# A change to a kernel

A Trainium2 kernel in raw Bass. Each change is traced through the code before it is run; then its result is given, and at the end why.

## The inputs

The reference program's inputs, by name, type and shape:

~~~text
x: float32 [12500, 256]
src: int32 [212500]
dst: int32 [212500]
edge_weight: float32 [212500]
L0_ffn_gamma: float32 [256]
L0_ffn_beta: float32 [256]
L0_ffn_Wr: float32 [256, 8]
L0_ffn_br: float32 [8]
L0_ffn_W1: float32 [8, 256, 512]
L0_ffn_b1: float32 [8, 512]
L0_ffn_W2: float32 [8, 512, 256]
L0_ffn_b2: float32 [8, 256]
~~~

## The kernel

This version passes the check below. Parts that the changes do not touch are left out, as marked.

~~~python
import numpy as np
import concourse.bass as bass
from concourse import mybir
from contextlib import ExitStack
F32 = mybir.dt.float32
F32R = mybir.dt.float32r
BF16 = mybir.dt.bfloat16
I32 = mybir.dt.int32
U32 = mybir.dt.uint32
ALU = mybir.AluOpType
ACT = mybir.ActivationFunctionType
AX = mybir.AxisListType
P = 128
N, D = 12500, 256
NEDGE = 212500
E, H = 8, 512
EPS = 1e-5
KD, KH = D // P, H // P
EROWS, ECOLS = 125, NEDGE // 125
EBLK = -(-ECOLS // P)
ELAST = ECOLS - (EBLK - 1) * P
EPARTS = ((0, 112), (112, EROWS))
EHALF = ((0, 7 * P), (7 * P, ECOLS))
HALF = 2
EARLY = 1
ROW0 = 9
PICK = 8
ROUNDS = -(-EBLK * EROWS // PICK)
G = 7
TILES = -(-N // P)
GROUPS = TILES // G
PARTS = ((0, 4), (4, G))
PAIRS = [(s, min(s + 2, G)) for s in range(0, G, 2)]
NP = len(PAIRS)
LAST = N - (TILES - 1) * P
PAIR = 2 * P
NPAIR = (2 * N - E) // PAIR + E
CAP = (TILES + 2) * P
SPARE = 2
TABLE = NPAIR + 7
SLOTS = E * CAP + SPARE * P
META = 4
ROW = D + META
OUT_ROWS = N + PAIR
SB = 4
PIECES = E * KD
ZB = 2
MB = 4
YB = 4
UN = 4
RZ = 3
TAIL = UN + NPAIR % UN
def wait_from(engine, sem, value):
    if not isinstance(value, int) or value > 0:
        engine.wait_ge(sem, value)
def used(g, q):
    return NP * g + max(q - 1, 0)
def wait_apart(engine, sem, value, apart):
    engine.wait_ge(sem, value)
    engine.sem_inc(apart, 1)
X_STEPS = 26
STATS_STEPS = 26
ROUTE_STEPS = 16
PLACE_STEPS = 10
def experts(nc, engine, tile_expert, i):
    _, numbers = nc.values_load_multi_w_load_instructions(
        tile_expert[0:1, bass.ds(UN * i, 8)], engines=(engine.engine,), min_val=0, max_val=E - 1,
        skip_runtime_bounds_check_because="the table is cut off at the last expert")
    return numbers
class Steps:
    def __init__(self, engine, sem, start):
        self.engine, self.sem, self.start, self.n = engine, sem, start, 0
# ... lines 73 to 79 left out
    def then(self, ins):
        self.did(ins)
        self.wait()
def build(nc, x, src, dst, edge_weight, gamma, beta, Wr, br, W1, b1, W2, b2, out):
    ctx = ExitStack()
    with ctx:
        def sb(name, shape, dt):
            return ctx.enter_context(nc.sbuf_tensor(name, shape, dt))
        def sem(name):
            return ctx.enter_context(nc.semaphore(name))
        slots = nc.dram_tensor("slots", [SLOTS, ROW], F32, kind="Internal").ap()
        b1_dram = nc.dram_tensor("b1_dram", [E, H], F32, kind="Internal").ap()
        w1 = sb("w1", [P, E, 2, KD, H], F32R)
        w1h, w1l = w1[:, :, 0, :, :], w1[:, :, 1, :, :]
        w2h = sb("w2h", [P, E, KH, D], F32R)
        w2l = sb("w2l", [P, E, KH, D], F32R)
# ... lines 96 to 98 left out
        before = sb("before", [P, P], BF16)
# ... lines 100 to 104 left out
        gam = sb("gam", [P, KD], F32)
        bet = sb("bet", [P, KD], F32)
        wr = sb("wr", [P, KD, E], F32)
        wrg = sb("wrg", [P, KD, E], F32)
        brb = sb("brb", [P, E], F32)
        lbias = sb("lbias", [P, E], F32)
        bet_e = sb("bet_e", [P, KD, E, E], F32)
        top = sb("top", [P, PICK], F32)
        pkey = sb("pkey", [P, PICK], F32)
        pw = sb("pw", [P, PICK], F32)
# ... lines 115 to 171 left out
        b1T = sb("b1T", [P, E * KH], F32)
        def front(name, shape, dt):
            return front_ctx.enter_context(nc.sbuf_tensor(name, shape, dt))
        front_ctx = ExitStack()
        table = front("table", [P, KD, D], F32)
        b1row = front("b1row", [E, H], F32)
        XG = G * D
        arena_x = front("arena_x", [P, 3 * XG], F32)
        arena_z = front("arena_z", [P, RZ * G * ROW], F32)
        stage_more = front("stage_more", [P, H], F32)
        xg = [arena_x[:, b * XG:(b + 1) * XG].rearrange("p (s d) -> p s d", s=G) for b in range(2)]
        xn = arena_x[:, 2 * XG:3 * XG].rearrange("p (s d) -> p s d", s=G)
        stage = [arena_z[:, i * H:(i + 1) * H] for i in range(3)] + [stage_more[:, :]]
        scaled = [arena_z[:, 3 * H:4 * H], arena_x[:, 2 * XG + 4 * D:2 * XG + 4 * D + H]]
        betb = arena_z[:, 4 * H:4 * H + KD * P].rearrange("p (k m) -> p k m", k=KD)
        table_id = arena_x[:, XG:XG + KD * D].rearrange("p (k d) -> p k d", k=KD)
        newer = arena_x[:, XG + KD * D:XG + 2 * KD * D].bitcast(I32).rearrange("p (k d) -> p k d", k=KD)
# ... lines 189 to 191 left out
        ECT = EBLK * EROWS
# ... lines 193 to 218 left out
        psum = ctx.enter_context(nc.psum_tensor("psum", [P, 8, 512], F32))
        bank = [psum[:, i, :] for i in range(8)]
        s_const = sem("s_const")
        dve_passed = sem("dve_passed")
        pool_passed = sem("pool_passed")
        raw_in = [sem(f"raw_in{h}") for h in range(2)]
        small_in = sem("small_in")
# ... lines 226 to 237 left out
        hot_ready = sem("hot_ready")
        new_ready = sem("new_ready")
        table_ready = sem("table_ready")
        stage_in = [sem(f"stage_in{i}") for i in range(SB)]
        w_high = sem("w_high")
        w_product = sem("w_product")
        w_low = sem("w_low")
        w_read = sem("w_read")
        bias_added = sem("bias_added")
        bias_out = sem("bias_out")
        b1_in = sem("b1_in")
        b2_in = sem("b2_in")
        lbias_mm = sem("lbias_mm")
        lbias_ready = sem("lbias_ready")
        wrg_ready = sem("wrg_ready")
# ... lines 253 to 260 left out
        xT_mm = sem("xT_mm")
# ... lines 262 to 307 left out
        def _(sp):
# ... lines 309 to 311 left out
                sp.dma_start(gam[:, :], gamma.rearrange("(k p) -> p k", p=P)).then_inc(small_in, 16)
                sp.dma_start(bet[:, :], beta.rearrange("(k p) -> p k", p=P)).then_inc(small_in, 16)
            sp.dma_start(brb[:, :], br.rearrange("(a e) -> a e", a=1).to_broadcast([P, E])).then_inc(small_in, 16)
            sp.dma_start(b1row[:, :], b1).then_inc(small_in, 16)
            sp.wait_ge(block_turned, EBLK)
            def load_x(g, b, h, full=True):
                lo, hi = PARTS[h]
                if full or h == 0:
                    sp.dma_start(xg[b][:, lo:hi, :], x_tiled[:, bass.ds(g * G + lo, hi - lo), :]).then_inc(x_in[b][h], 16)
                else:
                    sp.dma_start(xg[b][:, lo:hi - 1, :], x_tiled[:, g * G + lo:g * G + hi - 1, :]).then_inc(x_in[b][h], 16)
                    sp.dma_start(xg[b][0:LAST, G - 1, :], x[(TILES - 1) * P:N, :]).then_inc(x_in[b][h], 16)
            def turn_over(g, b, load=True, full=True):
                for h, (lo, hi) in enumerate(PARTS):
                    sp.wait_ge(g_added, NP * g + (hi + 1) // 2)
                    sp.dma_start(out_tiled[:, bass.ds(g * G + lo, hi - lo), :], x1g[:, lo:hi, :]).then_inc(x1_out[h], 16)
                    if load:
                        load_x(g + 2, b, h, full)
            w1_pieces = W1.rearrange("(i u) (k p) h -> i u k p h", u=2, p=P)
            w2_pieces = W2.rearrange("(i u) (k p) d -> i u k p d", u=2, p=P)
            def load_w1(i, b):
                before = SB * i + b + 1 - SB
                wait_from(sp, w_read, before)
                wait_from(sp, w_product, before)
                sp.dma_start(stage[b], w1_pieces[bass.ds(i, 1), b // 2, b % 2, :, :].rearrange("a p h -> p (a h)")).then_inc(stage_in[b], 16)
            for b in range(SB):
                load_w1(0, b)
            for h in range(2):
                load_x(0, 0, h)
            with sp.Fori(1, E // 2) as i:
                for b in range(SB):
                    load_w1(i, b)
            def load_w2(i, b):
                sp.dma_start(stage[b].rearrange("p (k d) -> p k d", k=2),
                             w2_pieces[bass.ds(i, 1), b // 2, 2 * (b % 2):2 * (b % 2) + 2, :, :].rearrange("a k p d -> p (a k) d")).then_inc(stage_in[b], 16)
            for b in range(SB):
                sp.wait_ge(w_read, PIECES - SB + b + 1)
                sp.wait_ge(w_product, PIECES - SB + b + 1)
                load_w2(0, b)
            def more_w2(lo, hi):
                with sp.Fori(lo, hi) as i:
                    for b in range(SB):
                        sp.wait_ge(w_low, PIECES + SB * (i - 1) + b + 1)
                        load_w2(i, b)
            more_w2(1, HALF)
            sp.wait_ge(table_ready, 1)
            for h in range(2):
                load_x(1, 1, h)
            more_w2(HALF, E // 2)
            sp.wait_ge(bias_added, 1)
            sp.dma_start(b1_dram, b1row[:, :]).then_inc(bias_out, 16)
            for u in range(2):
                turn_over(u, u)
            sp.wait_ge(bias_out, 16)
            with nc.allow_non_contiguous_dma(reason="a column for each expert and block"):
                sp.dma_start(b1T[:, :], b1_dram.rearrange("e (k p) -> p (e k)", p=P)).then_inc(b1_in, 16)
            for g in range(2, GROUPS - 3):
                turn_over(g, g % 2)
            turn_over(GROUPS - 3, 1, full=False)
            turn_over(GROUPS - 2, 0, load=False)
            lo, hi = PARTS[1]
            sp.wait_ge(g_added, NP * GROUPS)
            sp.dma_start(out_tiled[:, (GROUPS - 1) * G:(GROUPS - 1) * G + lo, :], x1g[:, 0:lo, :]).then_inc(x1_out[0], 16)
            sp.dma_start(out_tiled[:, (GROUPS - 1) * G + lo:TILES - 1, :], x1g[:, lo:G - 1, :]).then_inc(x1_out[1], 16)
            sp.dma_start(out[(TILES - 1) * P:N, :], x1g[0:LAST, G - 1, :]).then_inc(x1_out[1], 16)
            sp.wait_ge(s_const, 4)
            sp.dma_start(out[N:OUT_ROWS, :].rearrange("(n p) d -> p n d", p=P), filler[:, :, 0:D]).then_inc(filled, 16)
            sp.dma_start(slots[E * CAP:SLOTS, :].rearrange("(n p) d -> p n d", p=P), filler[:, :, :]).then_inc(filled, 16)
            sp.wait_ge(tables_ready, 1)
# ... lines 381 to 386 left out
            sp.wait_ge(filled, 16 * (E + 2))
            for b in range(RZ):
                sp.wait_ge(sent[b], 16 * 2 * G * len(range(b, GROUPS, RZ)))
            def pair_row(i, u):
                return sp.value_load(tile_i[0:1, 1, bass.ds(UN * i + u, 1)], min_val=0, max_val=SLOTS - PAIR)
            def load_z(r, u):
                sp.dma_start(zin[u % ZB][:, :, :], slots[bass.ds(r, PAIR), :].rearrange("(p n) d -> p n d", n=2)).then_inc(z_in[u % ZB], 16)
# ... lines 394 to 411 left out
        def _(pool):
# ... lines 413 to 426 left out
                               base=0, pattern=[[1, P]], channel_multiplier=-1)
            pool.memset(ones[:, :], 1.0)
            pool.memset(table[:, :, :], 0.0)
            pool.memset(bet_e[:, :, :, :], 0.0)
            pool.iota(first_no[:, :], pattern=[[0, 1]], base=1 - ROW0 * ECOLS, channel_multiplier=1, allow_small_or_imprecise_dtypes=True)
            pool.memset(score, 0.0).then_inc(score_zeroed, 1)
            pool.memset(running[:, :, 1:G + 1], 1.0)
# ... lines 434 to 439 left out
            pool.iota(base_e[:, :], pattern=[[CAP, E]], base=0, channel_multiplier=0, allow_small_or_imprecise_dtypes=True)
            pool.iota(rowok[:, :], pattern=[[0, 1]], base=0, channel_multiplier=1, allow_small_or_imprecise_dtypes=True)
            pool.iota(tok[:, :], pattern=[[P, G]], base=0, channel_multiplier=1, allow_small_or_imprecise_dtypes=True).then_inc(s_const, 1)
            def low(ready, c, target, full, high):
                wait_apart(pool, ready, c, pool_passed)
                pool.tensor_tensor(target, full, high, ALU.subtract).then_inc(w_low, 1)
            pool.wait_ge(block_turned, EBLK)
            pool.memset(table_id[:, :, :], 0.0).then_inc(scratch_ready, 1)
            def fetch(r):
                wait_apart(pool, wanted_ready, r + 1, pool_passed)
                for j in range(PICK):
                    pool.indirect_dma_start(pw[:, j:j + 1], None, edge_weight.rearrange("(n a) -> n a", a=1),
                                            bass.IndirectOffsetOnAxis(ap=wanted[:, j:j + 1], axis=0)).then_inc(weights_in, 16)
            fetch(0)
            with pool.Fori(0, E) as e:
                for k in range(KD):
                    wait_apart(pool, w_high, 2 * e + k + 1, pool_passed)
                    low(w_product, 2 * e + k + 1, w1l[:, bass.ds(e, 1), k, :].rearrange("p a h -> p (a h)"), scaled[k],
                        w1h[:, bass.ds(e, 1), k, :].rearrange("p a h -> p (a h)").bitcast(F32))
            def low2(lo, hi):
                with pool.Fori(lo, hi) as i:
                    for b in range(SB):
                        e, k = 2 * i + b // 2, b % 2
                        low(w_high, PIECES + SB * i + b + 1, w2l[:, bass.ds(e, 1), 2 * k:2 * k + 2, :].rearrange("p a k d -> p (a k d)"), stage[b],
                            w2h[:, bass.ds(e, 1), 2 * k:2 * k + 2, :].rearrange("p a k d -> p (a k d)").bitcast(F32))
            low2(0, HALF)
            pool.wait_ge(n_max_ready, 1)
            most = pool.value_load(n_max[0:1, 0:1], min_val=0, max_val=ECT)
            with pool.If(most > PICK):
                with pool.Fori(1, ROUNDS) as r:
                    with pool.If(most > PICK * r):
                        fetch(r)
            low2(HALF, E // 2)
            def send(g, b, full=True):
                wait_apart(pool, routed, g + 1, pool_passed)
                for s in range(G):
# ... lines 476 to 509 left out
        def _(pe):
# ... lines 511 to 523 left out
            for k in range(KD):
                last = nc.tensor.matmul(bank[6][:, 0:E], betb[:, k, :], wr[:, k, :], start=(k == 0), stop=(k == KD - 1))
            last.then_inc(lbias_mm, 1)
            def bias_product(e):
                for k in range(KD):
                    n = KD * e + k
                    pe.wait_ge(stage_in[n % SB], 16 * (n // SB) + 16)
                    nc.tensor.matmul(bank[7][0:E, :], bet_e[:, k, e, :], stage[n % SB], start=(n == 0), stop=(n == PIECES - 1)).then_inc(w_read, 1)
            for e in range(EARLY):
                bias_product(e)
            pe.wait_ge(n_max_ready, 1)
            most = pe.value_load(n_max[0:1, 0:1], min_val=0, max_val=ECT)
            def picks(r, late=()):
                pe.wait_ge(diag_ready, r + 1)
                for q in range(2):
                    nc.tensor.matmul(bank[q], ones[:, :], diag_key[:, 4 * q:4 * q + 4, :].rearrange("p j n -> p (j n)"), start=True, stop=True)
                    last = nc.tensor.matmul(bank[2 + q], ones[:, :], diag_no[:, 4 * q:4 * q + 4, :].rearrange("p j n -> p (j n)"), start=True, stop=True)
                last.then_inc(rows_ready, 1)
                for j in range(PICK):
                    if j < len(late):
                        bias_product(late[j])
                    pe.wait_ge(hot_ready, PICK * r + j + 1)
                    for m in range(KD):
                        last = nc.tensor.matmul(bank[4 * (1 - j % 2) + m], hot_s[j % 2][:, m * P:(m + 1) * P],
                                                hot_d[j % 2].rearrange("p a n -> p (a n)"), start=True, stop=True)
                    last.then_inc(new_ready, 1)
            picks(0, late=range(EARLY, E))
            with pe.If(most > PICK):
                with pe.Fori(1, ROUNDS) as r:
                    with pe.If(most > PICK * r):
# ... lines 554 to 586 left out
            def group(g, b, x_side=True, z_side=True, older=True):
                if x_side:
                    turn_x(g, 0)
                    turn_x(g, 1)
                    edge_product(g, 0)
                    turn_x(g, 2)
                    turn_x(g, 3)
                if older:
                    ranks(g - 2)
                if x_side:
                    edge_product(g, 1)
                if z_side:
                    turn_z(g - 1, 0, (g - 1) % RZ)
                    turn_z(g - 1, 1, (g - 1) % RZ)
                    logits(g - 1, 0)
                for q in range(2, NP):
                    if x_side:
                        edge_product(g, q)
                    if z_side:
                        turn_z(g - 1, q, (g - 1) % RZ)
                        logits(g - 1, q - 1)
                if z_side:
                    logits(g - 1, NP - 1)
# ... lines 610 to 614 left out
            ranks(GROUPS - 1)
            pe.wait_ge(routed, GROUPS)
            nc.tensor.matmul(bank[6][:, 0:E], onesb[:, :], earlier[:, :, G], start=True, stop=True).then_inc(count_mm, 1)
            pe.wait_ge(tables_ready, 1)
            pe.wait_ge(w_low, 2 * PIECES)
            def turn_pair(i, u):
                j, b = UN * i + u, u % 2
                pe.wait_ge(z_in[u % ZB], 16 * (UN // ZB) * i + 16 * (u // ZB) + 16)
# ... lines 623 to 673 left out
        def _(dve):
# ... lines 675 to 678 left out
                def half(a):
                    return a[0:EROWS, left:right]
# ... lines 681 to 685 left out
                t.then(v.tensor_tensor(half(src_i), half(src_i), half(place_raw), ALU.bitwise_or))
                v.scalar_tensor_tensor(out=half(key_raw), in0=half(junk), scalar=float(D), in1=half(key_raw), op0=ALU.is_lt, op1=ALU.mult).then_inc(keys_ready, 1)
            dve.wait_ge(s_const, 4)
            dve.wait_ge(small_in, 80)
            for k in range(KD):
                v.tensor_scalar(wrg[:, k, :], wr[:, k, :], gam[:, k:k + 1], None, ALU.mult)
                v.tensor_copy(bet_e[:, k, :, :].rearrange("p a b -> p (a b)")[:, 0:E * E:E + 1], bet[:, k:k + 1].to_broadcast([P, E]))
                last = v.tensor_scalar(betb[:, k, :], ones[:, :], bet[:, k:k + 1], None, ALU.mult)
            last.then_inc(wrg_ready, 1)
            dve.wait_ge(block_out, 4)
# ... lines 696 to 815 left out
                        pick_round(r, edge_before + per_round * r)
            v.memset(gap[:, :], 0.0).then_inc(table_ready, 1)
            v.tensor_tensor(lbias[:, :], bank[6][:, 0:E], brb[:, :], ALU.add).then_inc(lbias_ready, 1)
            dve.wait_ge(w_read, PIECES)
            v.tensor_tensor(b1row[:, :], bank[7][0:E, :], b1row[:, :], ALU.add).then_inc(bias_added, 1)
            def route(g, b, full=True):
                t = Steps(dve, route_step, ROUTE_STEPS * g)
                dve.wait_ge(logits_ready, NP * g + NP)
                t.did(v.tensor_tensor(lg[:, :, :], bank[6][:, 0:G * E].rearrange("p (s e) -> p s e", s=G), over_tiles(lbias[:, :]), ALU.add))
                yield
                for k, l in ((0, lg), (1, lg2)):
                    t.wait()
                    t.did(v.tensor_reduce(best[:, k, :], l[:, :, :], AX.X, ALU.max))
                    yield
                    t.wait()
                    t.did(v.tensor_tensor(tmp8[:, :, :], l[:, :, :], over_experts(best[:, k, :]), ALU.is_equal))
                    yield
                    t.wait()
                    t.did(v.tensor_tensor(tmp8[:, :, :], tmp8[:, :, :], over_tiles(first_e[:, :]), ALU.mult))
                    yield
                    t.wait()
                    t.did(v.tensor_reduce(which[:, k, :], tmp8[:, :, :], AX.X, ALU.max))
                    yield
                    t.wait()
                    t.did(v.tensor_tensor(oh[:, k, :, :], over_tiles(first_e[:, :]), over_experts(which[:, k, :]), ALU.is_equal))
                    yield
                    if k == 0:
                        t.wait()
                        t.did(v.scalar_tensor_tensor(out=lg2[:, :, :], in0=oh[:, 0, :, :], scalar=-3.0e38, in1=lg[:, :, :], op0=ALU.mult, op1=ALU.add))
                        yield
                v.tensor_tensor(gap[:, :], best[:, 1, :], best[:, 0, :], ALU.subtract).then_inc(gap_ready, 1)
                t.wait()
                by_tile = chosen[:, :, 1:G + 1].rearrange("p e s -> p s e")
                t.did(v.tensor_tensor(by_tile, oh[:, 0, :, :], oh[:, 1, :, :], ALU.add))
                if not full:
                    t.did(v.tensor_scalar(rowok[:, :], rowok[:, :], float(LAST), None, ALU.is_lt))
                    t.wait()
                    t.did(v.tensor_scalar(chosen[:, :, G], chosen[:, :, G], rowok[:, :], None, ALU.mult))
                yield
                t.wait(apart=dve_passed)
                v.tensor_tensor_scan(out=earlier[:, :, :].rearrange("p e s -> p (e s)"), data0=running[:, :, :].rearrange("p e s -> p (e s)"),
                                     data1=chosen[:, :, :].rearrange("p e s -> p (e s)"), initial=0.0, op0=ALU.mult, op1=ALU.add).then_inc(chosen_ready, 1)
                yield
                t.did(v.tensor_copy(zg[b][:, :, D], tok[:, :]))
                t.did(v.tensor_scalar(zg[b][:, :, D + 1], which[:, 0, :], -1.0, float(E), ALU.mult, ALU.add))
                t.wait()
                t.did(v.tensor_scalar(tok[:, :], tok[:, :], float(G * P), None, ALU.add))
                assert t.n == ROUTE_STEPS or not full, t.n
                yield
            def place(g, b):
                t = Steps(dve, place_step, PLACE_STEPS * g)
                dve.wait_ge(rank_ready, g + 1)
                t.did(v.tensor_tensor(rank[:, :, :], bank[7][:, 0:G * E].rearrange("p (e s) -> p s e", e=E), over_tiles(base_e[:, :]), ALU.add))
                t.did(v.tensor_copy(chosen[:, :, 0], earlier[:, :, G]))
                dve.wait_ge(egap_ready, g + 1)
                t.did(v.tensor_scalar(esum[:, :], egap[:, :], 1.0, None, ALU.add))
                yield
                t.wait()
                t.did(v.reciprocal(wtop[:, :], esum[:, :]))
                t.did(v.tensor_tensor(tmp8b[:, :, :], oh[:, 0, :, :], rank[:, :, :], ALU.mult))
                yield
                t.wait()
                t.did(v.tensor_copy(zg[b][:, :, D + 2], wtop[:, :]))
                t.did(v.tensor_tensor(wsec[:, :], egap[:, :], wtop[:, :], ALU.mult))
                with nc.allow_low_precision(reason="summed in float32, whole numbers below 2^24"):
                    t.did(v.tensor_reduce(pos[b][:, 0, :], tmp8b[:, :, :], AX.X, ALU.add))
                yield
                t.wait()
                t.did(v.tensor_tensor(zg[b][:, :, D + 3], wsec[:, :], wtop[:, :], ALU.subtract))
                t.did(v.tensor_tensor(tmp8b[:, :, :], oh[:, 1, :, :], rank[:, :, :], ALU.mult))
                yield
                t.wait()
                with nc.allow_low_precision(reason="summed in float32, whole numbers below 2^24"):
                    v.tensor_reduce(pos[b][:, 1, :], tmp8b[:, :, :], AX.X, ALU.add).then_inc(routed, 1)
                assert t.n == PLACE_STEPS, t.n
            def group(g, b, first=False, last=False, loads=1):
                t = Steps(dve, stats_step, STATS_STEPS * g)
                scales = iter(()) if last else x_scales(g + 1, 1 - b, loads)
                router = iter(()) if first else route(g - 1, (g - 1) % RZ)
                places = iter(()) if g < 2 else place(g - 2, (g - 2) % RZ)
                def fill(steps):
                    next(steps, None)
                if not first:
                    for _ in range(4):
                        fill(scales)
                for _ in places:
                    fill(scales)
                def add(q):
                    lo, hi = PAIRS[q]
                    if not first:
                        for h, part in enumerate(PARTS):
                            if lo == part[0]:
                                dve.wait_ge(x1_out[h], 16 * g)
                        dve.wait_ge(z_ready, G * (g - 1) + hi)
                    dve.wait_ge(g_ready, NP * g + q + 1)
                    v.tensor_tensor(x1g[:, lo:hi, :], bank[2 + q % 2][:, 0:(hi - lo) * D].rearrange("p (s d) -> p s d", d=D),
                                    xg[b][:, lo:hi, :], ALU.add).then_inc(g_added, 1)
                def stats(q):
                    dve.wait_ge(g_added, NP * g + q + 1)
                    for s in range(*PAIRS[q]):
                        t.did(v.bn_stats(bn6[:, 0, s, :], x1g[:, s, :]))
                        for _ in range(6 if q < 2 else 2):
                            fill(scales)
                add(0)
                add(1)
                for q in range(2, NP):
                    stats(q - 2)
                    add(q)
                for q in range(NP - 2, NP):
                    stats(q)
                fill(scales)
                t.wait(apart=dve_passed)
                for s in range(G):
                    t.did(v.bn_aggr(mv[:, 0, s, :], bn6[:, 0, s, :]))
                fill(scales)
                fill(router)
                t.wait()
                t.did(v.tensor_scalar(var_u[:, 0, :], mv[:, 0, :, 1], 1.0 + EPS, EPS * EPS, ALU.mult, ALU.add))
                fill(scales)
                fill(router)
                for _ in rsqrt(t, 0):
                    fill(scales)
                    fill(router)
                t.wait()
                shifts(0, z_scale_ready)
                for _ in scales:
                    pass
                for _ in router:
                    pass
                assert t.n == STATS_STEPS, t.n
            group(0, 0, first=True)
            group(1, 1)
            for g in range(2, GROUPS - 2):
                group(g, g % 2)
            group(GROUPS - 2, 0, loads=2)
            group(GROUPS - 1, 1, last=True)
            for _ in place(GROUPS - 2, (GROUPS - 2) % RZ):
                pass
            for _ in route(GROUPS - 1, (GROUPS - 1) % RZ, full=False):
                pass
            for _ in place(GROUPS - 1, (GROUPS - 1) % RZ):
                pass
# ... lines 958 to 997 left out
            def w_stage(i, u, e):
                j, b = UN * i + u, u % 2
                wait_from(dve, h_mm, 2 * (j - 1))
                v.tensor_copy(w1s[b][:, :, :, :].rearrange("p w k h -> p (w k h)"), w1[:, bass.ds(e, 1), :, :, :].rearrange("p a w k h -> p (a w k h)")).then_inc(w_staged, 1)
# ... lines 1002 to 1021 left out
                    h_low(i, u + 1, 1)
                y_rows(i, u)
                y_bias(i, u, es[u])
            dve.wait_ge(tables_ready, 1)
            es = experts(nc, dve, tile_i[:, 0, :], 0)
            w_stage(0, 0, es[0])
            w_stage(0, 1, es[1])
# ... lines 1029 to 1045 left out
        def _(act):
            def copy(out_, in_):
                return nc.scalar.activation(out_, in_, ACT.Copy)
# ... lines 1049 to 1059 left out
                if q == 3:
                    ins = copy(tv[0:ELAST, EBLK - 1, :], bv[0:ELAST, full, 0:EROWS])
                ins.then_inc(block_out, 1)
            act.wait_ge(small_in, 80)
            def high1(i, b):
                e, k = 2 * i + b // 2, b % 2
                act.wait_ge(stage_in[b], 16 * i + 16)
                nc.scalar.activation(w1h[:, bass.ds(e, 1), k, :].rearrange("p a h -> p (a h)"), stage[b], ACT.Copy,
                                     scale=gam[:, k:k + 1]).then_inc(w_high, 1)
                wait_from(act, w_low, SB * i + b - 1)
                nc.scalar.activation(scaled[k], stage[b], ACT.Copy, scale=gam[:, k:k + 1]).then_inc(w_product, 1)
            for b in range(SB):
                high1(0, b)
            with act.Fori(1, E // 2) as i:
                for b in range(SB):
                    high1(i, b)
            def high2(lo, hi):
                with act.Fori(lo, hi) as i:
                    for b in range(SB):
                        e, k = 2 * i + b // 2, b % 2
                        act.wait_ge(stage_in[b], 16 * i + 16 * (PIECES // SB) + 16)
                        copy(w2h[:, bass.ds(e, 1), 2 * k:2 * k + 2, :].rearrange("p a k d -> p (a k d)"), stage[b]).then_inc(w_high, 1)
            high2(0, HALF)
            def x_norm(g, s, b):
                wait_from(act, xT_mm, NP * (g - 1) + s // 2 + 1)
                nc.scalar.activation(xn[:, s, :], xg[b][:, s, :], ACT.Identity, scale=rs[:, 1, s:s + 1],
                                     bias=shift[:, 1, s:s + 1]).then_inc(xn_ready, 1)
# ... lines 1087 to 1095 left out
            def z_copy(g, q):
                act.wait_ge(zT_mm, NP * g + q + 1)
                wait_from(act, logits_ready, used(g, q))
                copy(zT[q % 2][:, 0:width(q)], bank[4 + q % 2][:, 0:width(q)]).then_inc(zT_ready, 1)
            def exp_gap(g):
                act.wait_ge(gap_ready, g + 1)
                nc.scalar.activation(egap[:, :], gap[:, :], ACT.Exp).then_inc(egap_ready, 1)
            def group(g, b, x_side=True, z_side=True, older=True):
                if x_side:
                    act.wait_ge(x_scale_ready, g + 1)
                    for s in range(3):
                        x_norm(g, s, b)
                    x_copy(g, 0)
                    x_norm(g, 3, b)
                    x_norm(g, 4, b)
                    x_copy(g, 1)
                    x_norm(g, 5, b)
                    x_norm(g, 6, b)
                    x_copy(g, 2)
                if older:
                    exp_gap(g - 2)
                if z_side:
                    act.wait_ge(z_scale_ready, g)
                    wait_from(act, sent[(g - 1) % RZ], 16 * 2 * G * ((g - 1) // RZ))
                    for s in range(4):
                        z_norm(g - 1, s, (g - 1) % RZ)
                    z_copy(g - 1, 0)
                if x_side:
                    x_copy(g, 3)
                if z_side:
                    z_norm(g - 1, 4, (g - 1) % RZ)
                    z_norm(g - 1, 5, (g - 1) % RZ)
                    z_copy(g - 1, 1)
                    z_norm(g - 1, 6, (g - 1) % RZ)
                    z_copy(g - 1, 2)
                    z_copy(g - 1, 3)
            act.wait_ge(table_ready, 1)
            act.wait_ge(w_low, PIECES)
            group(0, 0, z_side=False, older=False)
            high2(HALF, E // 2)
            act.wait_ge(w_low, 2 * PIECES)
            group(1, 1, older=False)
            for g in range(2, GROUPS):
                group(g, g % 2)
            group(GROUPS, 0, x_side=False)
            exp_gap(GROUPS - 1)
            nc.scalar.activation(first_gelu[:, :], ident[:, 0:1], ACT.Gelu)
            def x_high(i, u):
                j, b = UN * i + u, u % 2
                act.wait_ge(zx_mm, j + 1)
                wait_from(act, h_mm, 2 * (j - 1))
                copy(xh[b][:, :], bank[b]).then_inc(xh_ready, 1)
# ... lines 1148 to 1178 left out
                if left > 1:
                    hidden(i, u + 1, es[u + 1])
            act.wait_ge(tables_ready, 1)
            act.wait_ge(b1_in, 16)
            es = experts(nc, act, tile_i[:, 0, :], 0)
            x_high(0, 0)
            x_high(0, 1)
# ... lines 1186 to 1196 left out
_INS = ['x', 'src', 'dst', 'edge_weight', 'L0_ffn_gamma', 'L0_ffn_beta', 'L0_ffn_Wr', 'L0_ffn_br', 'L0_ffn_W1', 'L0_ffn_b1',
        'L0_ffn_W2', 'L0_ffn_b2']
def kernel(**inputs):
# ... lines 1200 to 1203 left out
    for name in _INS:
        a = np.ascontiguousarray(inputs[name])
        arrays[f"in_{name}_dram"] = a
        args.append(nc.dram_tensor(f"in_{name}_dram", a.shape, mybir.dt.from_np(a.dtype), kind="ExternalInput").ap())
    args.append(nc.dram_tensor("out_0_dram", (OUT_ROWS, D), F32, kind="ExternalOutput").ap())
# ... lines 1209 to 1212 left out
~~~

## The check

Each version is built for the chip and then run in the instruction-level simulator with its race detector on. The run must end, and the outputs must be finite and agree with the reference within bounds. A version can fail by a data race, a semaphore race, a deadlock, NaN or inf, wrong values, a read of memory that it has not written, or a refusal by the build. The simulator fills memory that was never written with NaN and refuses most reads of bytes that still belong to an earlier tile.

## Change 1, to the kernel above

~~~diff
--- before.py
+++ after.py
@@ -21,8 +21,6 @@
 ELAST = ECOLS - (EBLK - 1) * P
 EPARTS = ((0, 112), (112, EROWS))
 EHALF = ((0, 7 * P), (7 * P, ECOLS))
-HALF = 2
-EARLY = 1
 ROW0 = 9
 PICK = 8
 ROUNDS = -(-EBLK * EROWS // PICK)
@@ -42,8 +40,12 @@
 META = 4
 ROW = D + META
 OUT_ROWS = N + PAIR
-SB = 4
 PIECES = E * KD
+WHOLE = 2 * PIECES
+BESIDE = 12
+FIRST_BESIDE = 2
+WBUFS = 5
+WBUF = [n % 2 if n < BESIDE else (n - BESIDE) % WBUFS for n in range(WHOLE)]
 ZB = 2
 MB = 4
 YB = 4
@@ -55,6 +57,10 @@
         engine.wait_ge(sem, value)
 def used(g, q):
     return NP * g + max(q - 1, 0)
+def turn_of(n):
+    return sum(WBUF[m] == WBUF[n] for m in range(n))
+def last_user(n):
+    return max((m for m in range(n) if WBUF[m] == WBUF[n]), default=-1)
 def wait_apart(engine, sem, value, apart):
     engine.wait_ge(sem, value)
     engine.sem_inc(apart, 1)
@@ -88,7 +94,6 @@
         def sem(name):
             return ctx.enter_context(nc.semaphore(name))
         slots = nc.dram_tensor("slots", [SLOTS, ROW], F32, kind="Internal").ap()
-        b1_dram = nc.dram_tensor("b1_dram", [E, H], F32, kind="Internal").ap()
         w1 = sb("w1", [P, E, 2, KD, H], F32R)
         w1h, w1l = w1[:, :, 0, :, :], w1[:, :, 1, :, :]
         w2h = sb("w2h", [P, E, KH, D], F32R)
@@ -108,7 +113,7 @@
         wrg = sb("wrg", [P, KD, E], F32)
         brb = sb("brb", [P, E], F32)
         lbias = sb("lbias", [P, E], F32)
-        bet_e = sb("bet_e", [P, KD, E, E], F32)
+        b1raw = sb("b1raw", [P, E * KH], F32)
         top = sb("top", [P, PICK], F32)
         pkey = sb("pkey", [P, PICK], F32)
         pw = sb("pw", [P, PICK], F32)
@@ -174,15 +179,14 @@
             return front_ctx.enter_context(nc.sbuf_tensor(name, shape, dt))
         front_ctx = ExitStack()
         table = front("table", [P, KD, D], F32)
-        b1row = front("b1row", [E, H], F32)
+        wst_new = front("wst_new", [P, 2 * H], F32)
         XG = G * D
         arena_x = front("arena_x", [P, 3 * XG], F32)
         arena_z = front("arena_z", [P, RZ * G * ROW], F32)
         stage_more = front("stage_more", [P, H], F32)
         xg = [arena_x[:, b * XG:(b + 1) * XG].rearrange("p (s d) -> p s d", s=G) for b in range(2)]
         xn = arena_x[:, 2 * XG:3 * XG].rearrange("p (s d) -> p s d", s=G)
-        stage = [arena_z[:, i * H:(i + 1) * H] for i in range(3)] + [stage_more[:, :]]
-        scaled = [arena_z[:, 3 * H:4 * H], arena_x[:, 2 * XG + 4 * D:2 * XG + 4 * D + H]]
+        wst = [wst_new[:, i * H:(i + 1) * H] for i in range(2)] + [arena_x[:, 2 * XG + i * H:2 * XG + (i + 1) * H] for i in range(WBUFS - 2)]
         betb = arena_z[:, 4 * H:4 * H + KD * P].rearrange("p (k m) -> p k m", k=KD)
         table_id = arena_x[:, XG:XG + KD * D].rearrange("p (k d) -> p k d", k=KD)
         newer = arena_x[:, XG + KD * D:XG + 2 * KD * D].bitcast(I32).rearrange("p (k d) -> p k d", k=KD)
@@ -238,14 +242,12 @@
         hot_ready = sem("hot_ready")
         new_ready = sem("new_ready")
         table_ready = sem("table_ready")
-        stage_in = [sem(f"stage_in{i}") for i in range(SB)]
+        stage_in = [sem(f"stage_in{i}") for i in range(WBUFS)]
         w_high = sem("w_high")
-        w_product = sem("w_product")
         w_low = sem("w_low")
         w_read = sem("w_read")
-        bias_added = sem("bias_added")
-        bias_out = sem("bias_out")
         b1_in = sem("b1_in")
+        bias_ready = sem("bias_ready")
         b2_in = sem("b2_in")
         lbias_mm = sem("lbias_mm")
         lbias_ready = sem("lbias_ready")
@@ -312,7 +314,6 @@
                 sp.dma_start(gam[:, :], gamma.rearrange("(k p) -> p k", p=P)).then_inc(small_in, 16)
                 sp.dma_start(bet[:, :], beta.rearrange("(k p) -> p k", p=P)).then_inc(small_in, 16)
             sp.dma_start(brb[:, :], br.rearrange("(a e) -> a e", a=1).to_broadcast([P, E])).then_inc(small_in, 16)
-            sp.dma_start(b1row[:, :], b1).then_inc(small_in, 16)
             sp.wait_ge(block_turned, EBLK)
             def load_x(g, b, h, full=True):
                 lo, hi = PARTS[h]
@@ -329,51 +330,45 @@
                         load_x(g + 2, b, h, full)
             w1_pieces = W1.rearrange("(i u) (k p) h -> i u k p h", u=2, p=P)
             w2_pieces = W2.rearrange("(i u) (k p) d -> i u k p d", u=2, p=P)
-            def load_w1(i, b):
-                before = SB * i + b + 1 - SB
-                wait_from(sp, w_read, before)
-                wait_from(sp, w_product, before)
-                sp.dma_start(stage[b], w1_pieces[bass.ds(i, 1), b // 2, b % 2, :, :].rearrange("a p h -> p (a h)")).then_inc(stage_in[b], 16)
-            for b in range(SB):
-                load_w1(0, b)
+            def load_w(n):
+                m = last_user(n)
+                if m >= 0:
+                    sp.wait_ge(w_low, m + 1)
+                    if m >= PIECES:
+                        sp.wait_ge(w_read, m - PIECES + 1)
+                i, u, k = (n % PIECES) // 4, (n // 2) % 2, n % 2
+                if n < PIECES:
+                    sp.dma_start(wst[WBUF[n]].rearrange("p (k d) -> p k d", k=2),
+                                 w2_pieces[i:i + 1, u, 2 * k:2 * k + 2, :, :].rearrange("a k p d -> p (a k) d")).then_inc(stage_in[WBUF[n]], 16)
+                else:
+                    sp.dma_start(wst[WBUF[n]], w1_pieces[i:i + 1, u, k, :, :].rearrange("a p h -> p (a h)")).then_inc(stage_in[WBUF[n]], 16)
             for h in range(2):
                 load_x(0, 0, h)
-            with sp.Fori(1, E // 2) as i:
-                for b in range(SB):
-                    load_w1(i, b)
-            def load_w2(i, b):
-                sp.dma_start(stage[b].rearrange("p (k d) -> p k d", k=2),
-                             w2_pieces[bass.ds(i, 1), b // 2, 2 * (b % 2):2 * (b % 2) + 2, :, :].rearrange("a k p d -> p (a k) d")).then_inc(stage_in[b], 16)
-            for b in range(SB):
-                sp.wait_ge(w_read, PIECES - SB + b + 1)
-                sp.wait_ge(w_product, PIECES - SB + b + 1)
-                load_w2(0, b)
-            def more_w2(lo, hi):
-                with sp.Fori(lo, hi) as i:
-                    for b in range(SB):
-                        sp.wait_ge(w_low, PIECES + SB * (i - 1) + b + 1)
-                        load_w2(i, b)
-            more_w2(1, HALF)
             sp.wait_ge(table_ready, 1)
             for h in range(2):
                 load_x(1, 1, h)
-            more_w2(HALF, E // 2)
-            sp.wait_ge(bias_added, 1)
-            sp.dma_start(b1_dram, b1row[:, :]).then_inc(bias_out, 16)
             for u in range(2):
                 turn_over(u, u)
-            sp.wait_ge(bias_out, 16)
             with nc.allow_non_contiguous_dma(reason="a column for each expert and block"):
-                sp.dma_start(b1T[:, :], b1_dram.rearrange("e (k p) -> p (e k)", p=P)).then_inc(b1_in, 16)
+                sp.dma_start(b1raw[:, :], b1.rearrange("e (k p) -> p (e k)", p=P)).then_inc(b1_in, 16)
+            for n in range(2):
+                load_w(n)
             for g in range(2, GROUPS - 3):
                 turn_over(g, g % 2)
+                load_w(g)
             turn_over(GROUPS - 3, 1, full=False)
+            load_w(GROUPS - 3)
             turn_over(GROUPS - 2, 0, load=False)
+            sp.wait_ge(xT_mm, NP * GROUPS)
+            for n in range(BESIDE, BESIDE + WBUFS):
+                load_w(n)
             lo, hi = PARTS[1]
             sp.wait_ge(g_added, NP * GROUPS)
             sp.dma_start(out_tiled[:, (GROUPS - 1) * G:(GROUPS - 1) * G + lo, :], x1g[:, 0:lo, :]).then_inc(x1_out[0], 16)
             sp.dma_start(out_tiled[:, (GROUPS - 1) * G + lo:TILES - 1, :], x1g[:, lo:G - 1, :]).then_inc(x1_out[1], 16)
             sp.dma_start(out[(TILES - 1) * P:N, :], x1g[0:LAST, G - 1, :]).then_inc(x1_out[1], 16)
+            for n in range(BESIDE + WBUFS, WHOLE):
+                load_w(n)
             sp.wait_ge(s_const, 4)
             sp.dma_start(out[N:OUT_ROWS, :].rearrange("(n p) d -> p n d", p=P), filler[:, :, 0:D]).then_inc(filled, 16)
             sp.dma_start(slots[E * CAP:SLOTS, :].rearrange("(n p) d -> p n d", p=P), filler[:, :, :]).then_inc(filled, 16)
@@ -427,7 +422,6 @@
                                base=0, pattern=[[1, P]], channel_multiplier=-1)
             pool.memset(ones[:, :], 1.0)
             pool.memset(table[:, :, :], 0.0)
-            pool.memset(bet_e[:, :, :, :], 0.0)
             pool.iota(first_no[:, :], pattern=[[0, 1]], base=1 - ROW0 * ECOLS, channel_multiplier=1, allow_small_or_imprecise_dtypes=True)
             pool.memset(score, 0.0).then_inc(score_zeroed, 1)
             pool.memset(running[:, :, 1:G + 1], 1.0)
@@ -440,9 +434,6 @@
             pool.iota(base_e[:, :], pattern=[[CAP, E]], base=0, channel_multiplier=0, allow_small_or_imprecise_dtypes=True)
             pool.iota(rowok[:, :], pattern=[[0, 1]], base=0, channel_multiplier=1, allow_small_or_imprecise_dtypes=True)
             pool.iota(tok[:, :], pattern=[[P, G]], base=0, channel_multiplier=1, allow_small_or_imprecise_dtypes=True).then_inc(s_const, 1)
-            def low(ready, c, target, full, high):
-                wait_apart(pool, ready, c, pool_passed)
-                pool.tensor_tensor(target, full, high, ALU.subtract).then_inc(w_low, 1)
             pool.wait_ge(block_turned, EBLK)
             pool.memset(table_id[:, :, :], 0.0).then_inc(scratch_ready, 1)
             def fetch(r):
@@ -451,25 +442,12 @@
                     pool.indirect_dma_start(pw[:, j:j + 1], None, edge_weight.rearrange("(n a) -> n a", a=1),
                                             bass.IndirectOffsetOnAxis(ap=wanted[:, j:j + 1], axis=0)).then_inc(weights_in, 16)
             fetch(0)
-            with pool.Fori(0, E) as e:
-                for k in range(KD):
-                    wait_apart(pool, w_high, 2 * e + k + 1, pool_passed)
-                    low(w_product, 2 * e + k + 1, w1l[:, bass.ds(e, 1), k, :].rearrange("p a h -> p (a h)"), scaled[k],
-                        w1h[:, bass.ds(e, 1), k, :].rearrange("p a h -> p (a h)").bitcast(F32))
-            def low2(lo, hi):
-                with pool.Fori(lo, hi) as i:
-                    for b in range(SB):
-                        e, k = 2 * i + b // 2, b % 2
-                        low(w_high, PIECES + SB * i + b + 1, w2l[:, bass.ds(e, 1), 2 * k:2 * k + 2, :].rearrange("p a k d -> p (a k d)"), stage[b],
-                            w2h[:, bass.ds(e, 1), 2 * k:2 * k + 2, :].rearrange("p a k d -> p (a k d)").bitcast(F32))
-            low2(0, HALF)
             pool.wait_ge(n_max_ready, 1)
             most = pool.value_load(n_max[0:1, 0:1], min_val=0, max_val=ECT)
             with pool.If(most > PICK):
                 with pool.Fori(1, ROUNDS) as r:
                     with pool.If(most > PICK * r):
                         fetch(r)
-            low2(HALF, E // 2)
             def send(g, b, full=True):
                 wait_apart(pool, routed, g + 1, pool_passed)
                 for s in range(G):
@@ -524,30 +502,21 @@
             for k in range(KD):
                 last = nc.tensor.matmul(bank[6][:, 0:E], betb[:, k, :], wr[:, k, :], start=(k == 0), stop=(k == KD - 1))
             last.then_inc(lbias_mm, 1)
-            def bias_product(e):
-                for k in range(KD):
-                    n = KD * e + k
-                    pe.wait_ge(stage_in[n % SB], 16 * (n // SB) + 16)
-                    nc.tensor.matmul(bank[7][0:E, :], bet_e[:, k, e, :], stage[n % SB], start=(n == 0), stop=(n == PIECES - 1)).then_inc(w_read, 1)
-            for e in range(EARLY):
-                bias_product(e)
             pe.wait_ge(n_max_ready, 1)
             most = pe.value_load(n_max[0:1, 0:1], min_val=0, max_val=ECT)
-            def picks(r, late=()):
+            def picks(r):
                 pe.wait_ge(diag_ready, r + 1)
                 for q in range(2):
                     nc.tensor.matmul(bank[q], ones[:, :], diag_key[:, 4 * q:4 * q + 4, :].rearrange("p j n -> p (j n)"), start=True, stop=True)
                     last = nc.tensor.matmul(bank[2 + q], ones[:, :], diag_no[:, 4 * q:4 * q + 4, :].rearrange("p j n -> p (j n)"), start=True, stop=True)
                 last.then_inc(rows_ready, 1)
                 for j in range(PICK):
-                    if j < len(late):
-                        bias_product(late[j])
                     pe.wait_ge(hot_ready, PICK * r + j + 1)
                     for m in range(KD):
                         last = nc.tensor.matmul(bank[4 * (1 - j % 2) + m], hot_s[j % 2][:, m * P:(m + 1) * P],
                                                 hot_d[j % 2].rearrange("p a n -> p (a n)"), start=True, stop=True)
                     last.then_inc(new_ready, 1)
-            picks(0, late=range(EARLY, E))
+            picks(0)
             with pe.If(most > PICK):
                 with pe.Fori(1, ROUNDS) as r:
                     with pe.If(most > PICK * r):
@@ -615,8 +584,15 @@
             ranks(GROUPS - 1)
             pe.wait_ge(routed, GROUPS)
             nc.tensor.matmul(bank[6][:, 0:E], onesb[:, :], earlier[:, :, G], start=True, stop=True).then_inc(count_mm, 1)
+            for n in range(PIECES):
+                e, k = n // KD, n % KD
+                pe.wait_ge(stage_in[WBUF[PIECES + n]], 16 * turn_of(PIECES + n) + 16)
+                for hb in range(KH):
+                    last = nc.tensor.matmul(bank[7][:, KH * e + hb:KH * e + hb + 1], wst[WBUF[PIECES + n]][:, hb * P:(hb + 1) * P], bet[:, k:k + 1],
+                                            start=(k == 0), stop=(k == KD - 1))
+                last.then_inc(w_read, 1)
             pe.wait_ge(tables_ready, 1)
-            pe.wait_ge(w_low, 2 * PIECES)
+            pe.wait_ge(w_low, WHOLE)
             def turn_pair(i, u):
                 j, b = UN * i + u, u % 2
                 pe.wait_ge(z_in[u % ZB], 16 * (UN // ZB) * i + 16 * (u // ZB) + 16)
@@ -686,10 +662,9 @@
                 t.then(v.tensor_tensor(half(src_i), half(src_i), half(place_raw), ALU.bitwise_or))
                 v.scalar_tensor_tensor(out=half(key_raw), in0=half(junk), scalar=float(D), in1=half(key_raw), op0=ALU.is_lt, op1=ALU.mult).then_inc(keys_ready, 1)
             dve.wait_ge(s_const, 4)
-            dve.wait_ge(small_in, 80)
+            dve.wait_ge(small_in, 64)
             for k in range(KD):
                 v.tensor_scalar(wrg[:, k, :], wr[:, k, :], gam[:, k:k + 1], None, ALU.mult)
-                v.tensor_copy(bet_e[:, k, :, :].rearrange("p a b -> p (a b)")[:, 0:E * E:E + 1], bet[:, k:k + 1].to_broadcast([P, E]))
                 last = v.tensor_scalar(betb[:, k, :], ones[:, :], bet[:, k:k + 1], None, ALU.mult)
             last.then_inc(wrg_ready, 1)
             dve.wait_ge(block_out, 4)
@@ -816,8 +791,15 @@
                         pick_round(r, edge_before + per_round * r)
             v.memset(gap[:, :], 0.0).then_inc(table_ready, 1)
             v.tensor_tensor(lbias[:, :], bank[6][:, 0:E], brb[:, :], ALU.add).then_inc(lbias_ready, 1)
-            dve.wait_ge(w_read, PIECES)
-            v.tensor_tensor(b1row[:, :], bank[7][0:E, :], b1row[:, :], ALU.add).then_inc(bias_added, 1)
+            def low(n):
+                e, k = (n % PIECES) // KD, n % KD
+                dve.wait_ge(w_high, n + 1)
+                if n < PIECES:
+                    v.tensor_tensor(w2l[:, e, 2 * k:2 * k + 2, :].rearrange("p k d -> p (k d)"), wst[WBUF[n]],
+                                    w2h[:, e, 2 * k:2 * k + 2, :].rearrange("p k d -> p (k d)").bitcast(F32), ALU.subtract).then_inc(w_low, 1)
+                else:
+                    v.scalar_tensor_tensor(out=w1l[:, e, k, :], in0=wst[WBUF[n]], scalar=gam[:, k:k + 1], in1=w1h[:, e, k, :].bitcast(F32),
+                                           op0=ALU.mult, op1=ALU.subtract).then_inc(w_low, 1)
             def route(g, b, full=True):
                 t = Steps(dve, route_step, ROUTE_STEPS * g)
                 dve.wait_ge(logits_ready, NP * g + NP)
@@ -943,6 +925,8 @@
                 for _ in router:
                     pass
                 assert t.n == STATS_STEPS, t.n
+                if g > FIRST_BESIDE:
+                    low(g - FIRST_BESIDE - 1)
             group(0, 0, first=True)
             group(1, 1)
             for g in range(2, GROUPS - 2):
@@ -951,6 +935,8 @@
             group(GROUPS - 1, 1, last=True)
             for _ in place(GROUPS - 2, (GROUPS - 2) % RZ):
                 pass
+            for n in range(BESIDE - 1, BESIDE + 2 * WBUFS):
+                low(n)
             for _ in route(GROUPS - 1, (GROUPS - 1) % RZ, full=False):
                 pass
             for _ in place(GROUPS - 1, (GROUPS - 1) % RZ):
@@ -1022,6 +1008,12 @@
                     h_low(i, u + 1, 1)
                 y_rows(i, u)
                 y_bias(i, u, es[u])
+            for n in range(BESIDE + 2 * WBUFS, WHOLE):
+                low(n)
+            dve.wait_ge(w_read, PIECES)
+            dve.wait_ge(b1_in, 16)
+            v.tensor_tensor(b1T[:, :], bank[7][:, 0:E * KH], b1raw[:, :], ALU.add).then_inc(bias_ready, 1)
+            dve.wait_ge(w_low, WHOLE)
             dve.wait_ge(tables_ready, 1)
             es = experts(nc, dve, tile_i[:, 0, :], 0)
             w_stage(0, 0, es[0])
@@ -1060,26 +1052,14 @@
                 if q == 3:
                     ins = copy(tv[0:ELAST, EBLK - 1, :], bv[0:ELAST, full, 0:EROWS])
                 ins.then_inc(block_out, 1)
-            act.wait_ge(small_in, 80)
-            def high1(i, b):
-                e, k = 2 * i + b // 2, b % 2
-                act.wait_ge(stage_in[b], 16 * i + 16)
-                nc.scalar.activation(w1h[:, bass.ds(e, 1), k, :].rearrange("p a h -> p (a h)"), stage[b], ACT.Copy,
-                                     scale=gam[:, k:k + 1]).then_inc(w_high, 1)
-                wait_from(act, w_low, SB * i + b - 1)
-                nc.scalar.activation(scaled[k], stage[b], ACT.Copy, scale=gam[:, k:k + 1]).then_inc(w_product, 1)
-            for b in range(SB):
-                high1(0, b)
-            with act.Fori(1, E // 2) as i:
-                for b in range(SB):
-                    high1(i, b)
-            def high2(lo, hi):
-                with act.Fori(lo, hi) as i:
-                    for b in range(SB):
-                        e, k = 2 * i + b // 2, b % 2
-                        act.wait_ge(stage_in[b], 16 * i + 16 * (PIECES // SB) + 16)
-                        copy(w2h[:, bass.ds(e, 1), 2 * k:2 * k + 2, :].rearrange("p a k d -> p (a k d)"), stage[b]).then_inc(w_high, 1)
-            high2(0, HALF)
+            act.wait_ge(small_in, 64)
+            def high(n):
+                e, k = (n % PIECES) // KD, n % KD
+                act.wait_ge(stage_in[WBUF[n]], 16 * turn_of(n) + 16)
+                if n < PIECES:
+                    copy(w2h[:, e, 2 * k:2 * k + 2, :].rearrange("p k d -> p (k d)"), wst[WBUF[n]]).then_inc(w_high, 1)
+                else:
+                    nc.scalar.activation(w1h[:, e, k, :], wst[WBUF[n]], ACT.Copy, scale=gam[:, k:k + 1]).then_inc(w_high, 1)
             def x_norm(g, s, b):
                 wait_from(act, xT_mm, NP * (g - 1) + s // 2 + 1)
                 nc.scalar.activation(xn[:, s, :], xg[b][:, s, :], ACT.Identity, scale=rs[:, 1, s:s + 1],
@@ -1130,15 +1110,17 @@
                     z_copy(g - 1, 2)
                     z_copy(g - 1, 3)
             act.wait_ge(table_ready, 1)
-            act.wait_ge(w_low, PIECES)
             group(0, 0, z_side=False, older=False)
-            high2(HALF, E // 2)
-            act.wait_ge(w_low, 2 * PIECES)
             group(1, 1, older=False)
             for g in range(2, GROUPS):
                 group(g, g % 2)
+                high(g - FIRST_BESIDE)
             group(GROUPS, 0, x_side=False)
+            for n in range(BESIDE, BESIDE + 2 * WBUFS):
+                high(n)
             exp_gap(GROUPS - 1)
+            for n in range(BESIDE + 2 * WBUFS, WHOLE):
+                high(n)
             nc.scalar.activation(first_gelu[:, :], ident[:, 0:1], ACT.Gelu)
             def x_high(i, u):
                 j, b = UN * i + u, u % 2
@@ -1179,7 +1161,7 @@
                 if left > 1:
                     hidden(i, u + 1, es[u + 1])
             act.wait_ge(tables_ready, 1)
-            act.wait_ge(b1_in, 16)
+            act.wait_ge(bias_ready, 1)
             es = experts(nc, act, tile_i[:, 0, :], 0)
             x_high(0, 0)
             x_high(0, 1)
~~~

### Trace

1. The hunks in the diff's order.
 - Constants: `HALF`, `EARLY` and `SB` go. `WHOLE`, `BESIDE`, `FIRST_BESIDE`, `WBUFS` and `WBUF` come, with helpers `turn_of` and `last_user`.
 - Buffers: `b1_dram`, `bet_e`, `b1row`, `stage` and `scaled` go. `b1raw`, `wst_new` and `wst` come; three of the five `wst` lie in the `xn` part of `arena_x`.
 - Semaphores: `w_product`, `bias_added` and `bias_out` go, `bias_ready` comes, and `stage_in` has five entries.
 - sp: one DMA fewer on `small_in`; `load_w(n)` calls between the groups and after them; `b1` goes straight to `b1raw`.
 - pool: the `bet_e` memset and all low parts removed.
 - pe: `bias_product` removed; a bias loop into bank 7 after `count_mm`; the wait becomes `WHOLE`.
 - dve: `small_in` 64, `low(n)` added in three places, `b1T` formed from bank 7.
 - act: `small_in` 64, `high(n)` in three places, then `bias_ready`.

2. Numbers. TILES = 98, GROUPS = 14, NP = 4, PIECES = 16, WHOLE = 32. `WBUF` is n % 2 for n = 0 to 11; then 12 to 16 use buffers 0 to 4, 17 to 21 use 0 to 4, 22 to 26 likewise, 27 to 31 likewise. Pieces 0 to 15 are W2; 16 to 31 are W1.

3. `small_in`: do four DMAs reach 64? Old 80 is five increments of 16; the `b1row` one is removed, so four remain, the first in partly left-out lines. The printed waits on dve and act both become 64. This closes for the printed waits.

4. Beside the groups: can sp hang in `load_w(g)`? `load_w(2)` has last user 0 and waits for `w_low` >= 1, given by `low(0)` at the end of dve group 3. That group needs `x1_out` >= 48 and x of group 4. Both were issued by `turn_over(2)`, which stands before `load_w(2)`. `low(0)` needs `w_high` >= 1, from `high(0)` after act group 2, whose piece was loaded before the loop. Closed for g = 2.
 Middle trip g = 7: last user 5, `low(5)` ends dve group 8. It needs `x1_out` >= 128, and `turn_over(7)` issues the eighth output first. Closed.
 Last trip: `load_w(11)` waits for `low(9)`, at the end of dve group 12. That needs outputs 0 to 11 and x of group 13, both from `turn_over(11, ...)`. `high(11)` then runs after act group 13. Closed.

5. `wst[2]` to `wst[4]` overlay `xn`: 3 * 512 = 1536 floats inside XG = 1792. Is `xn` still being read when pieces 14 to 16 arrive? `sp.wait_ge(xT_mm, NP * GROUPS)` is 56, and `x_norm` itself counts NP per group on that semaphore, so all x turns are done. Closed.

6. Pieces 12 to 20. 12 waits for `low(10)` (dve end of group 13), 13 for `low(11)`, which dve issues after `place(12)`. `place(12)` needs `exp_gap(12)`, issued in act `group(GROUPS, 0, x_side=False)` before `high(12)`. 14, 15 and 16 have no last user. sp then waits for `g_added` 56 and sends the last rows. 17 has last user 12 and waits for `w_low` >= 13; `high(12)` and `low(12)` supply it. 18, 19 and 20 have last users 13, 14 and 15, all below PIECES, so they carry only `w_low` waits (14, 15, 16). All of these move forward.

7. Piece 21. `WBUF[21]` = 9 % 5 = 4 and `last_user(21)` = 16. The test `if m >= PIECES:` is now true for the first time: 16 >= 16, so sp runs `sp.wait_ge(w_read, 1)` after `sp.wait_ge(w_low, 17)`. `low(16)` supplies the 17. Who supplies the first `w_read`?
 The only increment printed is `last.then_inc(w_read, 1)` in the new pe loop. That loop stands after `pe.wait_ge(routed, GROUPS)`, which is `routed` >= 14.
 `routed` rises by one at the end of each `place`. The fourteenth is `place(GROUPS - 1, ...)`, on dve.

8. Where does dve stand? Its order after group 13 is `place(12)`, then `for n in range(BESIDE - 1, BESIDE + 2 * WBUFS): low(n)`, which is n = 11 to 21, and only then `route(13)` and `place(13)`. So `low(21)` comes before the fourteenth `routed`.
 `low(21)` begins with `dve.wait_ge(w_high, 22)`. That is `high(21)` on act, in its loop over 12 to 21. It waits for `stage_in[4]` >= 16 * 1 + 16 = 32, since `turn_of(21)` = 1. The second increment of 16 there is piece 21's DMA.

9. Could something break the cycle? sp waits for `w_read` 1 before issuing piece 21. pe cannot reach the bias loop before `routed` 14. dve cannot pass `low(21)` without `w_high` 22. act cannot pass `high(21)` without piece 21. `exp_gap(13)` also stands behind `high(21)`, so `place(13)` lacks `egap_ready` too.
 Could an earlier `w_read` exist? The old `bias_product` increments are removed, and dve's old wait with them. Could `routed` reach 14 early? `place` runs once per group and pool's `send` waits for it with g + 1, so thirteen are done at this point. The loop of waits is closed and depends on no timing.

10. Remaining places, briefly. The bias loop opens four columns of bank 7 with `start=(k == 0)` before any of them receives k = 1. The Trainium skill's page "PSUM — Partial Sum Buffer" says that a `first_mm` clears the written bits of the whole bank on the quadrants written. The starts of hb = 1, 2 and 3 therefore clear the bit of column hb = 0, and its k = 1 product overwrites instead of adding. On the chip only hb = 3 keeps both halves, so `b1T` would be wrong there for nonzero `beta`. This lies after `routed` 14 and is never reached.

11. Is bank 7 free for that loop? `place(13)` reads `rank` from it before its `routed` increment, and pe waits for 14. That closes.

12. New operands on dve: `low` takes two SBUF inputs starting at partition 0, with `gam[:, k:k + 1]` as a per-partition scalar, so no quadrant differs. `w1h` and `w2h` are written by act before `w_high`. Legal. The space overlaid by later pair buffers is in left-out lines and is not judged.

13. Weighing. The wrong accumulation is real but later. The wait cycle at piece 21 is met first and on every schedule: sp on `w_read`, pe on `routed`, dve on `w_high`, act on `stage_in[4]`. The forecast is that the kernel stops near the end of the routing phase in a deadlock.

Verdict before the run: it deadlocks (chance of passing: 2 in 100).

### Result

The version deadlocked.

~~~text
DeadlockException: Deadlock detected!
simulate(): machine quiescent with 66 timeline(s) still parked — deadlock:
  core 0 I-1223: parked on SemWait { wait: SyncWait { sync_type: semaphore, id: 161, ant_name: Some("routed"), wait_mode: sem_ge_imm, wait_value: Some(14), wait_reg: None }, receive_overhead_ns: 8 }
  core 0 I-188: parked on SemWait { wait: SyncWait { sync_type: semaphore, id: 128, ant_name: Some("w_read"), wait_mode: sem_ge_imm, wait_value: Some(1), wait_reg: None }, receive_overhead_ns: 0 }
  core 0 I-2918: parked on SemWait { wait: SyncWait { sync_type: semaphore, id: 159, ant_name: Some("chosen_ready"), wait_mode: sem_ge_imm, wait_value: Some(14), wait_reg: None }, receive_overhead_ns: 29 }
[cut]
~~~

## Trying a fix

Steps 7 to 9 hold. I-188 on `w_read` 1 is sp at piece 21; `chosen_ready` 14 and `routed` 14 are unmade by `route(13)` and `place(13)`, likely awaited in pe's `ranks(13)` and pool's `send`. The message is cut. Splitting before piece 21 frees both; step 10's starts need mending too.

~~~diff
--- before.py
+++ after.py
@@ -373,4 +373,6 @@
             sp.dma_start(out[N:OUT_ROWS, :].rearrange("(n p) d -> p n d", p=P), filler[:, :, 0:D]).then_inc(filled, 16)
             sp.dma_start(slots[E * CAP:SLOTS, :].rearrange("(n p) d -> p n d", p=P), filler[:, :, :]).then_inc(filled, 16)
+            sp.wait_ge(w_low, WHOLE)
+            sp.wait_ge(w_read, PIECES)
             sp.wait_ge(tables_ready, 1)
             for e in range(E):
@@ -585,11 +587,15 @@
             pe.wait_ge(routed, GROUPS)
             nc.tensor.matmul(bank[6][:, 0:E], onesb[:, :], earlier[:, :, G], start=True, stop=True).then_inc(count_mm, 1)
-            for n in range(PIECES):
-                e, k = n // KD, n % KD
-                pe.wait_ge(stage_in[WBUF[PIECES + n]], 16 * turn_of(PIECES + n) + 16)
+            for e in range(E):
+                for k in range(KD):
+                    n = PIECES + KD * e + k
+                    pe.wait_ge(stage_in[WBUF[n]], 16 * turn_of(n) + 16)
                 for hb in range(KH):
-                    last = nc.tensor.matmul(bank[7][:, KH * e + hb:KH * e + hb + 1], wst[WBUF[PIECES + n]][:, hb * P:(hb + 1) * P], bet[:, k:k + 1],
-                                            start=(k == 0), stop=(k == KD - 1))
-                last.then_inc(w_read, 1)
+                    for k in range(KD):
+                        n = PIECES + KD * e + k
+                        last = nc.tensor.matmul(bank[7][:, KH * e + hb:KH * e + hb + 1], wst[WBUF[n]][:, hb * P:(hb + 1) * P], bet[:, k:k + 1],
+                                                start=(k == 0), stop=(k == KD - 1))
+                        if hb == KH - 1:
+                            last.then_inc(w_read, 1)
             pe.wait_ge(tables_ready, 1)
             pe.wait_ge(w_low, WHOLE)
@@ -936,5 +942,5 @@
             for _ in place(GROUPS - 2, (GROUPS - 2) % RZ):
                 pass
-            for n in range(BESIDE - 1, BESIDE + 2 * WBUFS):
+            for n in range(BESIDE - 1, PIECES + WBUFS):
                 low(n)
             for _ in route(GROUPS - 1, (GROUPS - 1) % RZ, full=False):
@@ -1009,5 +1015,5 @@
                 y_rows(i, u)
                 y_bias(i, u, es[u])
-            for n in range(BESIDE + 2 * WBUFS, WHOLE):
+            for n in range(PIECES + WBUFS, WHOLE):
                 low(n)
             dve.wait_ge(w_read, PIECES)
@@ -1117,8 +1123,8 @@
                 high(g - FIRST_BESIDE)
             group(GROUPS, 0, x_side=False)
-            for n in range(BESIDE, BESIDE + 2 * WBUFS):
+            for n in range(BESIDE, PIECES + WBUFS):
                 high(n)
             exp_gap(GROUPS - 1)
-            for n in range(BESIDE + 2 * WBUFS, WHOLE):
+            for n in range(PIECES + WBUFS, WHOLE):
                 high(n)
             nc.scalar.activation(first_gelu[:, :], ident[:, 0:1], ACT.Gelu)
~~~

Pieces up to 20 need no `w_read`, so `place(13)` can finish and pe can release piece 21. Each bank 7 column now completes before another start clears its bits; both pieces of an expert fit in five buffers. The sp waits keep pair loads off the staging space, which they likely overlay. A left-out dependence on sp's later work, or other overlaid space, remains the main risk; the printed counts all close. Chance of passing: 73 in 100.

The patched version passed the check.

The run confirms that the pieces and waits now close and the outputs agree (not run on a chip). The cycle is cured. The bank 7 hunk and the two sp waits were not tested alone. Those waits rest on a guess at left-out buffers and may order too much, since they also hold back the left-out sp lines after `tables_ready`. Given up: pe starting an expert's first piece before its second arrives, and piece 21's high and low parts ahead of the last route.

## Why change 1 failed

The rule comes from the code: each engine meets its waits in its own program order, so a piece whose load waits for a reader on another engine cannot be demanded by engines that must first let that reader start. Before the change, `bias_product` ran on pe before the groups, and nothing it waited for came from `route` or `place`. The order is the program's own, so a chip would likely hang as well (not run); the debugging skill page lists unsatisfiable semaphore waits as a cause.

The trace in hindsight. The forecast before the run was right, and steps 7 to 9 decided it: 21 follows 16 in buffer 4, the awaited `stage_in[4]` value is 32, and thirteen `place` calls precede the loop.

One detail of step 13 is likely false: "pe on `routed`". pe most likely stands earlier, in the left-out part of `ranks(13)`; the cycle is unaffected.

Step 10's second fault is gone from the patched version, which finishes both halves of a column before the next column's start. No run shows that fault by itself: in the failing version the loop was never reached. Step 12 left the overlay by later buffers open; the patched version adds sp waits for it, and whether they were needed is not shown.

To carry over. When a load loop reuses a buffer only after a second consumer on another engine, check, for each piece with that wait, that nothing the second consumer needs before it gives the awaited count is itself held back until that piece has arrived.
